# Earlier preparation of the first four experts in the ViT tower kernel: row buffers, load order and the split of work between engines

A Trainium2 kernel in raw Bass, reviewed for correctness before it was run.

## The reference

~~~python
import numpy as np
import jax
import jax.numpy as jnp
def _softmax(x, axis=-1):
    return jax.nn.softmax(x, axis=axis)
def _gelu(x):
    return jax.nn.gelu(x, approximate=True)
def _silu(x):
    return jax.nn.silu(x)
def _sigmoid(x):
    return jax.nn.sigmoid(x)
def _layernorm(x, axis=-1, eps=1e-05):
    m = jnp.mean(x, axis=axis, keepdims=True)
    v = jnp.var(x, axis=axis, keepdims=True)
    return (x - m) / jnp.sqrt(v + eps)
def _scatter_add(tgt, idx, src, axis=0):
    return tgt.at[idx].add(src)
def _segment_sum(src, seg, n):
    return jax.ops.segment_sum(src, seg, n)
kernel_name = 'mk_vit_tower_postln_d1_tok_img1024_r4_bcb6dd'
def setup_inputs(seed: int=0):
    np.random.seed(seed)
    _w = jnp.asarray
    def _rec_inputs():
        import jax
        import jax.numpy as jnp
        _rk = jax.random.key(seed)
        x = -0.00016672 + 0.999947 * jax.random.normal(jax.random.fold_in(_rk, 1), (16, 3, 96, 96), jnp.float32)
        return x
    x = _rec_inputs()
    def _L0_tok_setup():
        import jax, jax.numpy as jnp
        import numpy as np
        EMBED_DIM = 256
        IMAGE_SIZE = 96
        CHANNELS = 3
        PATCH = 16
        NUM_PATCHES = (IMAGE_SIZE // PATCH) ** 2
        PATCH_DIM = PATCH * PATCH * CHANNELS
        def _patchify(x, patch):
            B, C, H, W = x.shape
            hp, wp = (H // patch, W // patch)
            x = x.reshape(B, C, hp, patch, wp, patch)
            x = x.transpose(0, 2, 4, 1, 3, 5)
            return x.reshape(B, hp * wp, C * patch * patch)
        key = jax.random.key(seed)
        k_x, k_w, k_b, k_cls, k_pos = jax.random.split(key, 5)
        x = jax.random.normal(k_x, (64, CHANNELS, IMAGE_SIZE, IMAGE_SIZE), dtype=jnp.float32)
        W = jax.random.normal(k_w, (EMBED_DIM, PATCH_DIM), dtype=jnp.float32) / np.sqrt(PATCH_DIM)
        b = jax.random.normal(k_b, (EMBED_DIM,), dtype=jnp.float32) * 0.01
        cls_token = jax.random.normal(k_cls, (1, 1, EMBED_DIM), dtype=jnp.float32)
        pos_embedding = jax.random.normal(k_pos, (1, 1 + NUM_PATCHES, EMBED_DIM), dtype=jnp.float32)
        return {'x': x, 'W': W, 'b': b, 'cls_token': cls_token, 'pos_embedding': pos_embedding}
    _L0_tok_all = _L0_tok_setup()
    _L0_tok_in = {k: v for k, v in _L0_tok_all.items() if k in ('W', 'b', 'cls_token', 'pos_embedding')}
    del _L0_tok_all
    def _L0_attn_setup():
        import jax, jax.numpy as jnp
        import numpy as np
        LN_EPS = 1e-05
        def _layernorm(x, g, b):
            mu = jnp.mean(x, axis=-1, keepdims=True)
            var = jnp.var(x, axis=-1, keepdims=True)
            return (x - mu) * jax.lax.rsqrt(var + LN_EPS) * g + b
        key = jax.random.key(seed)
        B, S, D, H = (2, 512, 256, 16)
        dh = D // H
        r = 48
        r_out = 192
        I = 4 * D
        r_mlp = 128
        ks = jax.random.split(key, 24)
        sc = lambda *sh: 0.02
        inp = {'hidden_states': jax.random.normal(ks[0], (B, S, D), jnp.float32), 'ln1_g': jnp.ones((D,), jnp.float32), 'ln1_b': jnp.zeros((D,), jnp.float32), 'ln2_g': jnp.ones((D,), jnp.float32), 'ln2_b': jnp.zeros((D,), jnp.float32), 'q_U': jax.random.normal(ks[1], (D, H, r), jnp.float32) * 0.02, 'q_V': jax.random.normal(ks[2], (H, r, dh), jnp.float32) * 0.02, 'q_b': jax.random.normal(ks[3], (H, dh), jnp.float32) * 0.02, 'k_U': jax.random.normal(ks[4], (D, H, r), jnp.float32) * 0.02, 'k_V': jax.random.normal(ks[5], (H, r, dh), jnp.float32) * 0.02, 'k_b': jax.random.normal(ks[6], (H, dh), jnp.float32) * 0.02, 'v_U': jax.random.normal(ks[7], (D, H, r), jnp.float32) * 0.02, 'v_V': jax.random.normal(ks[8], (H, r, dh), jnp.float32) * 0.02, 'v_b': jax.random.normal(ks[9], (H, dh), jnp.float32) * 0.02, 'out_U': jax.random.normal(ks[10], (D, r_out), jnp.float32) * 0.02, 'out_V': jax.random.normal(ks[11], (r_out, D), jnp.float32) * 0.02, 'out_b': jnp.zeros((D,), jnp.float32), 'fc1_U': jax.random.normal(ks[12], (D, r_mlp), jnp.float32) * 0.02, 'fc1_V': jax.random.normal(ks[13], (r_mlp, I), jnp.float32) * 0.02, 'fc1_b': jnp.zeros((I,), jnp.float32), 'fc2_U': jax.random.normal(ks[14], (I, r_mlp), jnp.float32) * 0.02, 'fc2_V': jax.random.normal(ks[15], (r_mlp, D), jnp.float32) * 0.02, 'fc2_b': jnp.zeros((D,), jnp.float32)}
        return inp
    _L0_attn_all = _L0_attn_setup()
    _L0_attn_in = {k: v for k, v in _L0_attn_all.items() if k in ('ln1_g', 'ln1_b', 'ln2_g', 'ln2_b', 'q_U', 'q_V', 'q_b', 'k_U', 'k_V', 'k_b', 'v_U', 'v_V', 'v_b', 'out_U', 'out_V', 'out_b', 'fc1_U', 'fc1_V', 'fc1_b', 'fc2_U', 'fc2_V', 'fc2_b')}
    del _L0_attn_all
    def _L0_ffn_setup():
        import jax, jax.numpy as jnp
        import numpy as np
        S, B, D = (256, 2, 256)
        E, TOPK = (15, 3)
        F = 256
        FS = 512
        def _uinit(k, shape, out_dim):
            std = out_dim ** (-0.5)
            return jax.random.uniform(k, shape, jnp.float32, -std, std)
        key = jax.random.key(seed)
        ks = jax.random.split(key, 10)
        return {'x': jax.random.normal(ks[0], (S, B, D), jnp.float32), 'gate_w': jax.random.normal(ks[1], (E, D), jnp.float32) * D ** (-0.5), 'fc1_w': _uinit(ks[2], (E, 2 * F, D), 2 * F), 'fc1_b': _uinit(ks[3], (E, 2 * F), 2 * F), 'geglu_mult': jnp.ones((E, F), jnp.float32), 'fc2_w': _uinit(ks[4], (E, D, F), D), 'fc2_b': _uinit(ks[5], (E, D), D), 's_fc1_w': _uinit(ks[6], (2 * FS, D), 2 * FS), 's_fc1_b': _uinit(ks[7], (2 * FS,), 2 * FS), 's_geglu_mult': jnp.ones((FS,), jnp.float32), 's_fc2_w': _uinit(ks[8], (D, FS), D), 's_fc2_b': _uinit(ks[9], (D,), D)}
    _L0_ffn_all = _L0_ffn_setup()
    _L0_ffn_in = {k: v for k, v in _L0_ffn_all.items() if k in ('gate_w', 'fc1_w', 'fc1_b', 'geglu_mult', 'fc2_w', 'fc2_b', 's_fc1_w', 's_fc1_b', 's_geglu_mult', 's_fc2_w', 's_fc2_b')}
    del _L0_ffn_all
    return {'x': x, 'L0_tok_W': _L0_tok_in['W'], 'L0_tok_b': _L0_tok_in['b'], 'L0_tok_cls_token': _L0_tok_in['cls_token'], 'L0_tok_pos_embedding': _L0_tok_in['pos_embedding'], 'L0_attn_ln1_g': _L0_attn_in['ln1_g'], 'L0_attn_ln1_b': _L0_attn_in['ln1_b'], 'L0_attn_ln2_g': _L0_attn_in['ln2_g'], 'L0_attn_ln2_b': _L0_attn_in['ln2_b'], 'L0_attn_q_U': _L0_attn_in['q_U'], 'L0_attn_q_V': _L0_attn_in['q_V'], 'L0_attn_q_b': _L0_attn_in['q_b'], 'L0_attn_k_U': _L0_attn_in['k_U'], 'L0_attn_k_V': _L0_attn_in['k_V'], 'L0_attn_k_b': _L0_attn_in['k_b'], 'L0_attn_v_U': _L0_attn_in['v_U'], 'L0_attn_v_V': _L0_attn_in['v_V'], 'L0_attn_v_b': _L0_attn_in['v_b'], 'L0_attn_out_U': _L0_attn_in['out_U'], 'L0_attn_out_V': _L0_attn_in['out_V'], 'L0_attn_out_b': _L0_attn_in['out_b'], 'L0_attn_fc1_U': _L0_attn_in['fc1_U'], 'L0_attn_fc1_V': _L0_attn_in['fc1_V'], 'L0_attn_fc1_b': _L0_attn_in['fc1_b'], 'L0_attn_fc2_U': _L0_attn_in['fc2_U'], 'L0_attn_fc2_V': _L0_attn_in['fc2_V'], 'L0_attn_fc2_b': _L0_attn_in['fc2_b'], 'L0_ffn_gate_w': _L0_ffn_in['gate_w'], 'L0_ffn_fc1_w': _L0_ffn_in['fc1_w'], 'L0_ffn_fc1_b': _L0_ffn_in['fc1_b'], 'L0_ffn_geglu_mult': _L0_ffn_in['geglu_mult'], 'L0_ffn_fc2_w': _L0_ffn_in['fc2_w'], 'L0_ffn_fc2_b': _L0_ffn_in['fc2_b'], 'L0_ffn_s_fc1_w': _L0_ffn_in['s_fc1_w'], 'L0_ffn_s_fc1_b': _L0_ffn_in['s_fc1_b'], 'L0_ffn_s_geglu_mult': _L0_ffn_in['s_geglu_mult'], 'L0_ffn_s_fc2_w': _L0_ffn_in['s_fc2_w'], 'L0_ffn_s_fc2_b': _L0_ffn_in['s_fc2_b']}
def reference(x, L0_tok_W, L0_tok_b, L0_tok_cls_token, L0_tok_pos_embedding, L0_attn_ln1_g, L0_attn_ln1_b, L0_attn_ln2_g, L0_attn_ln2_b, L0_attn_q_U, L0_attn_q_V, L0_attn_q_b, L0_attn_k_U, L0_attn_k_V, L0_attn_k_b, L0_attn_v_U, L0_attn_v_V, L0_attn_v_b, L0_attn_out_U, L0_attn_out_V, L0_attn_out_b, L0_attn_fc1_U, L0_attn_fc1_V, L0_attn_fc1_b, L0_attn_fc2_U, L0_attn_fc2_V, L0_attn_fc2_b, L0_ffn_gate_w, L0_ffn_fc1_w, L0_ffn_fc1_b, L0_ffn_geglu_mult, L0_ffn_fc2_w, L0_ffn_fc2_b, L0_ffn_s_fc1_w, L0_ffn_s_fc1_b, L0_ffn_s_geglu_mult, L0_ffn_s_fc2_w, L0_ffn_s_fc2_b):
    import jax
    import jax.numpy as jnp
    def _L0_tok_ref(x, W, b, cls_token, pos_embedding):
        import jax, jax.numpy as jnp
        import numpy as np
        EMBED_DIM = 256
        IMAGE_SIZE = 96
        CHANNELS = 3
        PATCH = 16
        NUM_PATCHES = (IMAGE_SIZE // PATCH) ** 2
        PATCH_DIM = PATCH * PATCH * CHANNELS
        def _patchify(x, patch):
            B, C, H, W = x.shape
            hp, wp = (H // patch, W // patch)
            x = x.reshape(B, C, hp, patch, wp, patch)
            x = x.transpose(0, 2, 4, 1, 3, 5)
            return x.reshape(B, hp * wp, C * patch * patch)
        B = x.shape[0]
        patches = _patchify(x, PATCH)
        tokens = jnp.einsum('bnd,ed->bne', patches, W) + b
        cls = jnp.broadcast_to(cls_token, (B, 1, EMBED_DIM))
        out = jnp.concatenate([cls, tokens], axis=1)
        return out + pos_embedding
    def _L0_attn_ref(hidden_states, ln1_g, ln1_b, ln2_g, ln2_b, q_U, q_V, q_b, k_U, k_V, k_b, v_U, v_V, v_b, out_U, out_V, out_b, fc1_U, fc1_V, fc1_b, fc2_U, fc2_V, fc2_b):
        import jax, jax.numpy as jnp
        import numpy as np
        LN_EPS = 1e-05
        def _layernorm(x, g, b):
            mu = jnp.mean(x, axis=-1, keepdims=True)
            var = jnp.var(x, axis=-1, keepdims=True)
            return (x - mu) * jax.lax.rsqrt(var + LN_EPS) * g + b
        B, S, D = hidden_states.shape
        H, dh = (q_V.shape[0], q_V.shape[2])
        x = _layernorm(hidden_states, ln1_g, ln1_b)
        Q = jnp.einsum('bsd,dhr,hre->bhse', x, q_U, q_V) + q_b[None, :, None, :]
        Pk = jnp.einsum('bsd,dhr->bhsr', x, k_U)
        Pv = jnp.einsum('bsd,dhr->bhsr', x, v_U)
        K = jnp.einsum('bhsr,hrd->bhsd', Pk, k_V) + k_b[None, :, None, :]
        V = jnp.einsum('bhsr,hrd->bhsd', Pv, v_V) + v_b[None, :, None, :]
        scale = 1.0 / jnp.sqrt(jnp.asarray(dh, x.dtype))
        scores = jnp.einsum('bhse,bhte->bhst', Q, K) * scale
        causal = jnp.tril(jnp.ones((S, S), bool))
        scores = jnp.where(causal[None, None], scores, jnp.asarray(-1000000000.0, scores.dtype))
        attn = jax.nn.softmax(scores, axis=-1)
        ctx = jnp.einsum('bhst,bhtd->bhsd', attn, V)
        ctx = ctx.transpose(0, 2, 1, 3).reshape(B, S, D)
        attn_out = ctx @ out_U @ out_V + out_b
        h = hidden_states + attn_out
        x2 = _layernorm(h, ln2_g, ln2_b)
        hmid = jax.nn.gelu(x2 @ fc1_U @ fc1_V + fc1_b, approximate=True)
        mlp_out = hmid @ fc2_U @ fc2_V + fc2_b
        return h + mlp_out
    def _L0_ffn_ref(x, gate_w, fc1_w, fc1_b, geglu_mult, fc2_w, fc2_b, s_fc1_w, s_fc1_b, s_geglu_mult, s_fc2_w, s_fc2_b):
        import jax, jax.numpy as jnp
        import numpy as np
        S, B, D = (256, 2, 256)
        E, TOPK = (15, 3)
        F = 256
        FS = 512
        def _uinit(k, shape, out_dim):
            std = out_dim ** (-0.5)
            return jax.random.uniform(k, shape, jnp.float32, -std, std)
        s, b, d = x.shape
        xt = x.reshape(-1, d)
        T = xt.shape[0]
        logits = xt @ gate_w.T
        scores = jax.nn.softmax(logits, axis=-1)
        topk_w, topk_idx = jax.lax.top_k(scores, TOPK)
        topk_w = topk_w / (jnp.sum(topk_w, axis=-1, keepdims=True) + 1e-20)
        comb = jnp.zeros((T, E), xt.dtype).at[jnp.arange(T)[:, None], topk_idx].add(topk_w)
        h = jnp.einsum('td,efd->etf', xt, fc1_w) + fc1_b[:, None, :]
        xh, g = (h[..., :F], h[..., F:])
        a = jax.nn.gelu(g, approximate=False) * xh * geglu_mult[:, None, :]
        yexp = jnp.einsum('etf,edf->etd', a, fc2_w) + fc2_b[:, None, :]
        y = jnp.einsum('etd,te->td', yexp, comb)
        hs = xt @ s_fc1_w.T + s_fc1_b
        xs, gs = (hs[..., :FS], hs[..., FS:])
        as_ = jax.nn.gelu(gs, approximate=False) * xs * s_geglu_mult
        ys = as_ @ s_fc2_w.T + s_fc2_b
        return (y + ys).reshape(s, b, d)
    h = _L0_tok_ref(x, L0_tok_W, L0_tok_b, L0_tok_cls_token, L0_tok_pos_embedding)
    h = _layernorm(h + _L0_attn_ref(h, L0_attn_ln1_g, L0_attn_ln1_b, L0_attn_ln2_g, L0_attn_ln2_b, L0_attn_q_U, L0_attn_q_V, L0_attn_q_b, L0_attn_k_U, L0_attn_k_V, L0_attn_k_b, L0_attn_v_U, L0_attn_v_V, L0_attn_v_b, L0_attn_out_U, L0_attn_out_V, L0_attn_out_b, L0_attn_fc1_U, L0_attn_fc1_V, L0_attn_fc1_b, L0_attn_fc2_U, L0_attn_fc2_V, L0_attn_fc2_b), axis=-1)
    h = _layernorm(h + _L0_ffn_ref(h, L0_ffn_gate_w, L0_ffn_fc1_w, L0_ffn_fc1_b, L0_ffn_geglu_mult, L0_ffn_fc2_w, L0_ffn_fc2_b, L0_ffn_s_fc1_w, L0_ffn_s_fc1_b, L0_ffn_s_geglu_mult, L0_ffn_s_fc2_w, L0_ffn_s_fc2_b), axis=-1)
    return h
_drawn_inputs = setup_inputs
def setup_inputs(seed=0):
    import zlib
    import numpy as np
    out = dict(_drawn_inputs(seed))
    spreads = {'L0_attn_ln1_g': (1.0, 0.6),
     'L0_attn_ln1_b': (0.0, 0.8),
     'L0_attn_ln2_g': (1.0, 0.6),
     'L0_attn_ln2_b': (0.0, 0.8),
     'L0_attn_out_b': (0.0, 2.0),
     'L0_attn_fc1_b': (0.0, 0.8),
     'L0_attn_fc2_b': (0.0, 2.0),
     'L0_ffn_geglu_mult': (1.0, 0.6),
     'L0_ffn_s_geglu_mult': (1.0, 0.6)}
    factors = {'L0_tok_b': 7.407,
     'L0_attn_q_U': 8.0,
     'L0_attn_q_V': 8.0,
     'L0_attn_q_b': 8.0,
     'L0_attn_k_U': 8.0,
     'L0_attn_k_V': 8.0,
     'L0_attn_k_b': 200.0,
     'L0_attn_v_U': 8.0,
     'L0_attn_v_V': 8.0,
     'L0_attn_v_b': 8.0,
     'L0_attn_out_U': 8.0,
     'L0_attn_out_V': 8.0,
     'L0_attn_fc1_U': 8.0,
     'L0_attn_fc1_V': 8.0,
     'L0_attn_fc2_U': 8.0,
     'L0_attn_fc2_V': 8.0,
     'L0_ffn_fc1_b': 8.0,
     'L0_ffn_s_fc1_b': 8.0}
    for name, (base, spread) in spreads.items():
        noise = np.random.default_rng([zlib.crc32(name.encode()), seed]).standard_normal(out[name].shape)
        drawn = base * np.exp(spread * noise) if base else spread * noise
        out[name] = jnp.asarray(drawn.astype(out[name].dtype))
    for name, factor in factors.items():
        out[name] = (out[name] * factor).astype(out[name].dtype)
    return out
~~~

## The kernel before

This version passed the check below.

Parts that the change does not touch are left out, as marked.

~~~python
from contextlib import ExitStack
import numpy as np
import concourse.bass as bass
from concourse import mybir
F32 = mybir.dt.float32
BF16 = mybir.dt.bfloat16
I32 = mybir.dt.int32
U32 = mybir.dt.uint32
ACT = mybir.ActivationFunctionType
ALU = mybir.AluOpType
AX = mybir.AxisListType
P = 128
B, CH, IMG, PATCH = 16, 3, 96, 16
NPATCH = (IMG // PATCH) ** 2
S = NPATCH + 1
T = B * S
NH = 2
HB = B // NH
HT = T // NH
HP = HB * NPATCH
D = 256
DC = D // P
KP = CH * PATCH * PATCH // P
EC = 256 + B * NPATCH
H, DH, R = 16, 16, 48
HC = P // DH
DV = DH + 1
RB = HC * R // P
COMPOSE = ((0, 0), (1, 0), (2, 1), (3, 2), (1, 1), (2, 2))
HR = HC // 2
R_OUT, RO = 192, 96
R_MLP = 128
FI = 4 * D
FIC = FI // P
E, TOPK, F, FS = 15, 3, 256, 512
NS = FS // F
NE = NS + E
FC = F // P
W1C, W2C = DC * 2 * F, FC * D
WC = W1C + W2C
SHARED_COLS = WC + 3 * FC
G3 = 3
GROUPS = (3, 3, 3, 3, 2, 2)
NG = len(GROUPS)
PAIRS = B // 2
QB = 64
QROWS = QB + S
PSLOT = (1, 2, 4, 5, 0, 3)
TT = 5
LAST = T - (TT - 1) * P
SQ = 32
NQ = P // SQ
QT = HT // NQ
TPAD = TT * P
EPS = 1e-5
OP_BANK = (0, 2)
HM_BANK, Z2_BANK, MO_BANK = 6, 4, 2
SUM_BANK = (6, 7, 5, 4, 3)
WARMS = 9
LOG_COLS = 20
NEWTON = 3
BIG = 3e38
TM = 64
PT = P // TM
NT = ((T * TOPK - E) // TM + E + PT - 1) // PT
NTT = NT * PT
YROWS = NT * P + TOPK * T
NCOPY = NT - E
NOVER = NTT - E
RT_END = 28
NXG = 6
NYS = 4
ROWS_AHEAD = 4
LESS_TO = (3, 7, E)
MULT_POOL, MULT_MLP = 2, 7
EARLY = 8
_v = 0
def _col(n):
    global _v
    _v += n
    return _v - n
C_TOKB, C_POS, C_CLS = _col(DC), _col(DC * S), _col(DC)
C_LN1G, C_LN1B, C_LN2G, C_LN2B = _col(DC), _col(DC), _col(DC), _col(DC)
C_QB, C_KB, C_VB = _col(DC), _col(DC), _col(DC)
C_FC1B, C_RES = _col(FIC), _col(2 * DC)
NVEC = _v
_v = 0
C_ID, C_BLK, C_GRP, C_CAUS, C_ROWS, C_HEAD = _col(P), _col(HR), _col(DC * G3), _col(S), _col(RB * 4), _col(H)
NCST = _v
_v = 0
C_TRI, C_IOTA, C_TILE, C_128E, C_CA = _col(P), _col(P), _col(NTT), _col(E), _col(E)
C_VALID, C_RESET, C_INV = _col(TT * E), _col(TT * E), _col(TOPK * TT)
C_PLACE, C_FIRST = _col(1), _col(TOPK * TT)
C_DST, C_DUMP = _col(TOPK * TT), _col(NT)
NRTE = _v
def vit_tower_kernel(nc, embed, vecs, csts, vrows, ut, out_u, out_v, fc1_u, fc1_v, fc2_u, fc2_v,
                     gate, shared, experts, mults, bias1, rtes, b2, out, comb_dram, x_dram, y_dram):
    ctx = ExitStack()
    with ctx:
        def sb(name, shape, dt=F32):
            return ctx.enter_context(nc.sbuf_tensor(name, shape, dt))
        def sem(name):
            return ctx.enter_context(nc.semaphore(name))
        emb_mem = sb("embed_sb", [P, KP * EC])
        emb = emb_mem[:, :].rearrange("p (k n) -> p k n", k=KP)
        tw_sb, pt_sb = emb[:, :, 0:D], emb[:, :, D:EC]
        pt_mem, tw_mem = emb_mem[:, 0:KP * B * NPATCH], emb_mem[:, KP * B * NPATCH:KP * EC]
        vec = sb("vec_sb", [P, NVEC])
        cst = sb("cst_sb", [P, NCST])
        ident = cst[:, C_ID:C_ID + P]
        ones_t = sb("ones_t", [P, P])
        ones_d = ones_t[:, :]
        spr = sb("spr", [P, NQ * P])
        eps_t = sb("eps_t", [P, 1])
        warm_t = sb("warm_t", [P, WARMS])
        ident_bf = sb("ident_bf", [P, S], BF16)
        caus_bf = sb("caus_bf", [P, HC * S], BF16)
        h0_mem = sb("h0", [P, DC * T])
        h0 = h0_mem[:, :].rearrange("p (c t) -> p c t", c=DC)
        xn_mem = sb("xn", [P, DC * T])
        xn = xn_mem[:, :].rearrange("p (c t) -> p c t", c=DC)
        cT_mem = sb("cT", [P, DC * T])
        cT = cT_mem[:, :].rearrange("p (c t) -> p c t", c=DC)
        h1_mem = sb("h1", [P, DC * T])
        h1 = h1_mem[:, :].rearrange("p (c t) -> p c t", c=DC)
        hs = sb("hs", [P, DC, T])
        wres = sb("wres", [P, E * WC])
        room = [EARLY * WC]
        def within(cols):
            at = room[0]
            room[0] += cols
            assert room[0] <= E * WC
            return wres[:, at:at + cols]
        attn_at = room[0]
        qT, kT, vT = (within(DC * T).rearrange("p (c t) -> p c t", c=DC) for _ in range(3))
        kblk = within(2 * 2 * DC * HR * S).rearrange("p (a u c h s) -> p a u c h s", a=2, u=2, c=DC, h=HR)
        vst = within(2 * DC * 2 * G3 * S).rearrange("p (a c u s) -> p a c u s", a=2, c=DC, u=2)
        assert 3 * DC * RB * D <= room[0] - attn_at
        ut_sb = wres[:, attn_at:attn_at + 3 * DC * RB * D].rearrange("p (i c b d) -> p i c b d", i=3, c=DC, b=RB)
        soft_mem = within(4 * H * S)
        wqkv = within(3 * DC * D).rearrange("p (i c d) -> p i c d", i=3, c=DC)
        h3 = sb("h3", [P, DC, T])
        fac_mem = sb("fac_mem", [P, ROWS_AHEAD * 2 * F])
        vr_sb = fac_mem[:, 0:3 * DC * RB * DH].rearrange("p (i b d) -> p i b d", i=3 * DC, b=RB)
        vx = cT_mem[:, 0:3 * DC * RB * 4 * DH].rearrange("p (i b e d) -> p i b e d", i=3 * DC, b=RB, e=4)
        ou_sb = fac_mem[0:RO, 3 * D:5 * D].rearrange("p (i d) -> p i d", i=2)
        ov_sb = fac_mem[0:RO, 5 * D:7 * D].rearrange("p (i d) -> p i d", i=2)
        wo = sb("wo", [P, DC, D])
        ln_mem = sb("ln_mem", [P, 2 * DC * T])
        xc, sq = (ln_mem[:, i * DC * T:(i + 1) * DC * T].rearrange("p (n c t) -> p n c t", n=NH, c=DC)
                  for i in range(2))
# ... lines 152 to 184 left out
        b2_sb = sb("b2_sb", [NE, D])
        stage_mem = sb("stage", [P, NS * SHARED_COLS])
        stage = stage_mem[:, :].rearrange("p (e n) -> p e n", e=NS)
        mult = sb("mult", [P, E * FC])
        rte = sb("rte", [P, NRTE])
        tri_bf = sb("tri_bf", [P, P], BF16)
        ones_bf = sb("ones_bf", [P, P], BF16)
# ... lines 192 to 229 left out
        f2u_mem = f2u[:, :, :].rearrange("p f r -> p (f r)")
        h3_mem = h3[:, :, :].rearrange("p c t -> p (c t)")
        copy_w1 = [stage_mem[:, 0:W1C], stage_mem[:, WC:WC + W1C], pt_mem[:, NXG * D:NXG * D + W1C],
                   f1v[:, 0:W1C], xn_mem[:, 0:W1C], h0_mem[:, 0:W1C]]
        copy_w2 = [stage_mem[:, W1C:WC], stage_mem[:, WC + W1C:2 * WC], pt_mem[:, NXG * D + W1C:NXG * D + WC],
                   f2u_mem[:, 0:W2C], f2u_mem[:, W2C:2 * W2C], h3_mem[:, 0:W2C]]
        yr = wres[:, 0:TT * TOPK * D].rearrange("p (t k d) -> p t k d", t=TT, k=TOPK)
        def w1(e, c):
            return wres[:, bass.ds(e * WC + c * 2 * F, 2 * F)]
        def w2(e, f):
            return wres[:, bass.ds(e * WC + W1C + f * D, D)]
        def column(i):
            return (i + NCOPY) % NT
        ps = ctx.enter_context(nc.psum_tensor("ps", [P, 8, 512], F32))
        ld_emb = [sem(f"ld_emb{k}") for k in range(KP)]
# ... lines 245 to 247 left out
        ld_mlp = sem("ld_mlp")
        ld_sh = [sem(f"ld_sh{e}") for e in range(NS)]
        ld_w = [sem(f"ld_w{j}") for j in range(EARLY // 2)]
        ld_rte = sem("ld_rte")
        ld_xg = [sem(f"ld_xg{j}") for j in range(NXG)]
        ld_y = [sem(f"ld_y{t}") for t in range(TT)]
# ... lines 254 to 272 left out
        scaled, scaled_a = sem("scaled"), sem("scaled_act")
        ld_row = [sem(f"ld_row{j}") for j in range(ROWS_AHEAD)]
        less_done = sem("less_done")
        xr_mm, xr_out = sem("xr_mm"), sem("xr_out")
# ... lines 277 to 293 left out
            Norm("ln1", 4, 6, steps=("out", "aff")), Norm("ln2", 0, 0, steps=("out",)), Norm("ln3", 0, 2, steps=("aff",)))
        f1u_done, nw_done = sem("f1u_done"), sem("nw_done")
        mean_mm, centred_h0, w_cen = (sem(n) for n in ("mean_mm", "centred_h0", "w_cen"))
        VAR = 384
        def half(t, n):
            return t[:, :, n * HT:(n + 1) * HT]
        def mm(o, w, x, start=True, stop=True):
            return nc.tensor.matmul(o, w, x, start=start, stop=stop)
        def over_pairs(turn):
            for p in range(PAIRS):
                turn(p, p % 2, min(3, PAIRS - 1 - p))
        def keys_block(eng, p, par, u, c):
            return eng.tensor_tensor(
                kblk[:, par, u, c],
                kT[:, c, bass.ds(p * (2 * S) + u * S, S)].unsqueeze(1).to_broadcast([P, HR, S]),
                cst[:, C_BLK:C_BLK + HR].unsqueeze(2).to_broadcast([P, HR, S]), ALU.mult)
        def after(eng, semaphore, count):
            if not (isinstance(count, int) and count == 0):
                eng.wait_ge(semaphore, count)
        def shared_units(unit):
            for k in range(2 * NS * FC):
                unit(k, k % 4, k // FC % NS, k // (NS * FC))
        def expert_here(eng, e):
            eng.wait_ge(ld_w[e // 2 % (EARLY // 2)], 32 * (e // EARLY) + (16 if e == E - 1 else 32))
        def less_first(pool, e):
            expert_here(pool, e)
            pool.wait_ge(ld_row[e % ROWS_AHEAD], 16 * (e // ROWS_AHEAD + 1))
            row = fac_mem[:, e % ROWS_AHEAD * 2 * F:(e % ROWS_AHEAD + 1) * 2 * F]
            for c in range(DC):
                nc.gpsimd.tensor_tensor(w1(e, c), w1(e, c), row, ALU.subtract).then_inc(less_done, 1)
        def all_scaled(eng):
            eng.wait_ge(scaled, FC * (NS + MULT_POOL))
            eng.wait_ge(scaled_a, FC * (E - MULT_POOL))
        def rows_written(eng):
            for j in range(NYS):
                eng.wait_ge(st_y[j], 16 * ((NT - 1 - j) // NYS + 1))
            eng.wait_ge(y2_mm, NT)
        def read_rows(eng, t):
            rows = P if t < TT - 1 else LAST
            at = NT * P + t * P * TOPK
            eng.dma_start(yr[0:rows, t], y_dram[at:at + rows * TOPK, :].rearrange("(r k) d -> r k d", k=TOPK)) \
                .then_inc(ld_y[t], 16)
        PROJ_BANK = (4, 5, 6, 7, 0, 1, 4, 5, 6, 7, 4, 5)
        block = ctx.enter_context(nc.Block())
        @block.sync
        def _(sp):
            for k in range(KP):
                sp.dma_start(emb[:, k], embed[:, k]).then_inc(ld_emb[k], 16)
            sp.dma_start(vec[:, :], vecs).then_inc(ld_vec, 16)
            sp.dma_start(cst[:, :], csts).then_inc(ld_cst, 16)
            sp.dma_start(fac_mem[:, 0:3 * DC * RB * DH], vrows).then_inc(ld_vr, 16)
            for i in range(3):
                sp.dma_start(wres[:, attn_at + i * DC * RB * D:attn_at + (i + 1) * DC * RB * D], ut[:, i]) \
                    .then_inc(ld_qkv[i], 16)
            sp.dma_start(ou_sb[:, :], out_u).then_inc(ld_out, 16)
            sp.dma_start(ov_sb[:, :], out_v).then_inc(ld_out, 16)
            sp.dma_start(f1u[:, :], fc1_u).then_inc(ld_mlp, 16)
            sp.dma_start(f1v[:, :], fc1_v).then_inc(ld_mlp, 16)
            sp.dma_start(f2u[:, :], fc2_u).then_inc(ld_mlp, 16)
            sp.dma_start(f2v[:, :], fc2_v).then_inc(ld_mlp, 16)
            sp.dma_start(gw[:, :], gate).then_inc(ld_mlp, 16)
            sp.dma_start(b2_sb[:, :], b2).then_inc(ld_mlp, 16)
            for e in range(NS):
                sp.dma_start(stage[:, e], shared[:, e]).then_inc(ld_sh[e], 16)
            sp.dma_start(mult[:, :], mults).then_inc(ld_rte, 16)
            sp.dma_start(rte[:, :], rtes).then_inc(ld_rte, 16)
            def load_expert(e):
                if e >= EARLY and e % 2 == 0:
                    expert_here(sp, e - EARLY)
                sp.dma_start(wres[:, e * WC:(e + 1) * WC], experts[e * P:(e + 1) * P, :]) \
                    .then_inc(ld_w[e // 2 % (EARLY // 2)], 16)
            def load_row(e):
                if e >= ROWS_AHEAD:
                    sp.wait_ge(less_done, DC * (e - ROWS_AHEAD + 1))
                sp.dma_start(fac_mem[:, e % ROWS_AHEAD * 2 * F:(e % ROWS_AHEAD + 1) * 2 * F],
                             experts[e * P:e * P + 1, 0:2 * F].to_broadcast([P, 2 * F])) \
                    .then_inc(ld_row[e % ROWS_AHEAD], 16)
            for e in range(EARLY):
                load_expert(e)
            sp.wait_ge(cmp_mm, 4)
            for e in range(ROWS_AHEAD):
                load_row(e)
            sp.wait_ge(ct_mm, PAIRS)
            for e in range(EARLY, E):
                load_expert(e)
                if EARLY + 2 <= e < EARLY + 5:
                    load_row(e - EARLY - 2 + ROWS_AHEAD)
            for e in range(ROWS_AHEAD + 3, E):
                load_row(e)
            def store_rows(lo, hi):
                full = min(hi, TT - 1)
                sp.dma_start(x_dram[lo * P:full * P, :].rearrange("(t p) d -> p t d", p=P),
                             rows_st[:, lo:full]).then_inc(st_x, 16)
            sp.wait_ge(xr_out, 1)
            store_rows(0, 2)
            sp.wait_ge(xr_out, 2)
            store_rows(2, 4)
            sp.wait_ge(xr_out, 3)
            sp.dma_start(x_dram[(TT - 1) * P:T, :], rows_st[0:LAST, TT - 1]).then_inc(st_x, 16)
            sp.wait_ge(less_done, DC * E)
            sp.dma_start(wres[0:1, :].rearrange("p (e n) -> p e n", e=E)[:, :, 0:2 * F],
                         bias1.rearrange("(o e) n -> o e n", o=1)).then_inc(ld_rte, 16)
            sp.wait_ge(comb_done, 2)
            for q in range(4):
                rows = comb_dram.rearrange("e (t q c) -> e t q c", q=4, c=32)[:, :, q, :]
                sp.dma_start(rows, combT[32 * q:32 * q + NE, :, :]).then_inc(st_comb, 16)
            sp.wait_ge(st_comb, 64)
            sp.dma_start(comb17[:, :], comb_dram[:, 0:T]).then_inc(ld_c17, 16)
            sp.wait_ge(own_done, 1)
            all_scaled(sp)
            for k in range(NCOPY):
                e = sp.value_load(owner_i[0:1, NT + k:NT + k + 1], min_val=0, max_val=E - 1)
# ... lines 406 to 420 left out
        def _(pool):
            def stage_keys(p, par):
                if not (isinstance(p, int) and p < 2):
                    pool.wait_ge(s_mm, p - 1)
                for u, c in ((0, 0), (0, 1)):
                    keys_block(nc.gpsimd, p, par, u, c).then_inc(staged, 1)
            def stage_values(p, par):
                if isinstance(p, int):
                    pool.wait_ge(vt_done, 2 if p < PAIRS // 2 else 4)
                if not (isinstance(p, int) and p < 2):
                    pool.wait_ge(v_mm, p - 1)
                for c in range(DC):
                    for u in range(2):
                        pool.tensor_tensor(
                            vst[:, par, c, u].rearrange("p (r s) -> p r s", r=G3),
                            vT[:, c, bass.ds(p * (2 * S) + u * S, S)].unsqueeze(1).to_broadcast([P, G3, S]),
                            cst[:, C_GRP + c * G3:C_GRP + (c + 1) * G3].unsqueeze(2).to_broadcast([P, G3, S]),
                            ALU.mult).then_inc(v_staged, 1)
            pool.wait_ge(ld_cst, 16)
            pool.wait_ge(ld_vr, 16)
            for b in range(RB):
                nc.gpsimd.tensor_tensor(
                    vx[:, :, b], vr_sb[:, :, b].unsqueeze(2).to_broadcast([P, 3 * DC, 4, DH]),
                    cst[:, C_ROWS + 4 * b:C_ROWS + 4 * b + 4].unsqueeze(1).unsqueeze(3).to_broadcast([P, 3 * DC, 4, DH]),
                    ALU.mult).then_inc(vx_done, 1)
            pool.wait_ge(k_done, 2)
            stage_keys(0, 0)
            stage_keys(1, 1)
            stage_values(0, 0)
            stage_values(1, 1)
            stage_keys(2, 0)
            def turn(p, par, ahead):
                if ahead >= 3:
                    stage_keys(p + 3, 1 - par)
                if ahead >= 2:
                    stage_values(p + 2, par)
                if isinstance(p, int) and p == 0:
                    pool.wait_ge(k_done, 4)
                    pool.wait_ge(vt_done, 4)
            over_pairs(turn)
            def times_mult(w, factors):
                for f in range(FC):
                    pool.tensor_scalar(w[:, f * D:(f + 1) * D], w[:, f * D:(f + 1) * D],
                                       factors[:, f:f + 1], None, ALU.mult).then_inc(scaled, 1)
            def shared_mult(e):
                pool.wait_ge(ld_sh[e], 16)
                times_mult(stage[:, e, W1C:WC], stage[:, e, WC + 2 * FC:WC + 3 * FC])
            def expert_mult(e):
                expert_here(pool, e)
                times_mult(wres[:, e * WC + W1C:(e + 1) * WC], mult[:, e * FC:(e + 1) * FC])
            def sums(n):
                pool.wait_ge(op_done, DC * (n + 1))
                pool.tensor_tensor(half(hs, n), xc[:, n], half(h1, n), ALU.add).then_inc(sum_done, 1)
            pool.wait_ge(cmp_mm, 5)
            for c in range(DC):
                pool.tensor_scalar(f1u[:, c], f1u[:, c], vec[:, C_LN2G + c:C_LN2G + c + 1], None, ALU.mult) \
                    .then_inc(f1u_done, 1)
            shared_mult(0)
            for c in range(DC):
                pool.wait_ge(op_done, c + 1)
                nc.gpsimd.tensor_tensor(sq[:, 0, c], h1[:, c, 0:HT], h1[:, c, 0:HT], ALU.mult).then_inc(ln2.sq, 1)
            sums(0)
            shared_mult(1)
            pool.wait_ge(ld_rte, 32)
            pool.tensor_copy(tri_bf[:, :], rte[:, C_TRI:C_TRI + P]).then_inc(tri_done, 1)
            pool.wait_ge(ln2.out, DC)
            for e in range(LESS_TO[0]):
                less_first(pool, e)
            pool.wait_ge(ln2.rs, 2)
            sums(1)
            for e in range(LESS_TO[0], LESS_TO[1]):
                less_first(pool, e)
            pool.wait_ge(ln3.rs, 1)
            for e in range(LESS_TO[1], LESS_TO[2]):
                less_first(pool, e)
            for e in range(MULT_POOL):
                expert_mult(e)
            def gather(i):
                if i >= NXG:
                    pool.wait_ge(xt_mm, i - NXG + 1)
                pool.indirect_dma_start(
                    out=xg[:, i % NXG], out_offset=None, in_=x_dram[:, :],
                    in_offset=bass.IndirectOffsetOnAxis(ap=gather_i[:, column(i):column(i) + 1], axis=0),
                ).then_inc(ld_xg[i % NXG], 16)
            def scatter(i):
                if i == 0:
                    pool.wait_ge(idx_done, 2)
                pool.wait_ge(ys_done, i + 1)
                pool.indirect_dma_start(
                    out=y_dram[:, :],
                    out_offset=bass.IndirectOffsetOnAxis(ap=dest_i[:, column(i):column(i) + 1], axis=0),
                    in_=ys[:, i % NYS], in_offset=None,
                ).then_inc(st_y[i % NYS], 16)
            pool.wait_ge(idx_done, 1)
            pool.wait_ge(st_x, 48)
            for i in range(NXG):
                gather(i)
            for i in range(NT):
# ... lines 519 to 525 left out
        def _(act):
# ... lines 527 to 622 left out
            def expert_mult(e, f):
                expert_here(act, e)
                at = e * WC + W1C + f * D
                nc.scalar.activation(wres[:, at:at + D], wres[:, at:at + D], ACT.Copy,
                                     scale=mult[:, e * FC + f:e * FC + f + 1]).then_inc(scaled_a, 1)
            act.wait_ge(ld_rte, 32)
            def mlp_gelu(g):
                f = g % FIC
# ... lines 631 to 633 left out
            for g in range(NH * FIC):
                mlp_gelu(g)
                if 2 <= g < 2 + FC * (MULT_MLP - MULT_POOL):
                    expert_mult(MULT_POOL + (g - 2) // FC, g % FC)
                if g == 1:
                    squares(ln2, 1, half(h1, 1), op_done, True)
                if g == 11:
                    squares(ln3, 0, half(hs, 0), mo_done, True)
            warm(ACT.Sqrt)
            squares(ln3, 1, half(hs, 1), mo_done, True)
            std(ln3, 1)
            warm(ACT.Gelu)
# ... lines 646 to 653 left out
            def unit(k, u, e, n):
# ... lines 655 to 658 left out
                nc.scalar.activation(gel[:, j], ps[:, 4 + 2 * j, 0:HT], ACT.Gelu,
                                     bias=stage[:, e, WC + j:WC + j + 1]).then_inc(gel_done, 1)
                if k in (1, 2, 3):
                    rows_out(k - 1)
                if 3 <= k < 7:
                    for e in range(MULT_MLP + 2 * (k - 3), MULT_MLP + 2 * (k - 2)):
                        for f in range(FC):
                            expert_mult(e, f)
# ... lines 667 to 719 left out
        def _(dve):
# ... lines 721 to 735 left out
            nc.vector.tensor_copy(caus_bf[:, :].rearrange("p (h s) -> p h s", h=HC),
                                  cst[:, C_CAUS:C_CAUS + S].unsqueeze(1).to_broadcast([P, HC, S])).then_inc(init_done, 1)
            for u in range(2):
                nc.vector.tensor_copy(v3[:, u, :, DH], cst[0:G3 * S, C_HEAD:C_HEAD + H]).then_inc(init_done, 1)
            dve.wait_ge(ld_vec, 16)
            pos = vec[:, C_POS:C_POS + DC * S].rearrange("p (c s) -> p c s", c=DC)
            for c in range(DC):
                hv = h0[:, c, :].rearrange("p (b s) -> p b s", b=B)
                nc.vector.tensor_scalar(hv[:, :, 0], pos[:, c, 0:1].to_broadcast([P, B]),
                                        vec[:, C_CLS + c:C_CLS + c + 1], None, ALU.add).then_inc(emb_done, 1)
            for n in range(NH):
                for c in range(DC):
                    dve.wait_ge(emb_mm, 2 * n + c + 1)
                    hv = h0[:, c, :].rearrange("p (b s) -> p b s", b=B)
                    nc.vector.scalar_tensor_tensor(
                        hv[:, n * HB:(n + 1) * HB, 1:S],
                        ps[:, 2 * n + c, 0:HP].rearrange("p (b s) -> p b s", b=HB),
                        vec[:, C_TOKB + c:C_TOKB + c + 1],
                        pos[:, c, 1:S].unsqueeze(1).to_broadcast([P, HB, NPATCH]),
                        ALU.add, ALU.add).then_inc(emb_done, 1)
            def centre(n):
                dve.wait_ge(mean_mm, n + 1)
                nc.vector.tensor_tensor(
                    xc[:, n], half(h0, n),
                    ps[:, 6 + n, 0:HT].unsqueeze(1).to_broadcast([P, DC, HT]),
                    ALU.subtract).then_inc(centred_h0, 1)
            def centre_biases():
                dve.wait_ge(mean_mm, NH + 1)
                nc.vector.tensor_tensor(
                    res_b[:, :, :], vec[:, C_RES:C_RES + 2 * DC].rearrange("p (c v) -> p c v", c=DC),
                    ps[:, 3, 0:2].unsqueeze(1).to_broadcast([P, DC, 2]), ALU.subtract).then_inc(centred_h0, 1)
            def centre_weights():
                dve.wait_ge(ld_out, 32)
# ... lines 769 to 772 left out
                nc.vector.scalar_tensor_tensor(
                    ov_sb[:, :, :], w_sum[0:RO, 0:2].unsqueeze(2).to_broadcast([RO, 2, D]), -1.0 / D, ov_sb[:, :, :],
                    ALU.mult, ALU.add).then_inc(w_cen, 1)
                dve.wait_ge(w_cen, 2)
                nc.vector.scalar_tensor_tensor(
                    f2v[:, :], w_sum[:, 2:3].to_broadcast([P, D]), -1.0 / D, f2v[:, :],
                    ALU.mult, ALU.add).then_inc(w_cen, 1)
            def spread_out(ln, n):
                return ps[:, ln.banks[n]:ln.banks[n] + 2, 0:2 * QT]
            def by_bank(x):
                return x.rearrange("p (b t) -> p b t", b=2)
            def inverse_std(ln, n):
                dve.wait_ge(ln.sd, 1 if ln is ln3 else n + 1)
# ... lines 786 to 832 left out
            def by_head(par):
                return ps[0:QROWS, 2 * par:2 * par + 2, 0:HC * S].rearrange("p c (h s) -> p c h s", h=HC)
            def maxima(p, par):
                dve.wait_ge(s_mm, p + 1)
                nc.vector.tensor_reduce(mx[0:QROWS, par].rearrange("p (c h) -> p c h", c=DC), by_head(par),
                                        AX.X, ALU.max).then_inc(s_max, 1)
            def centred(p, par):
# ... lines 840 to 842 left out
                nc.vector.tensor_tensor(
                    dsc[0:QROWS, par].rearrange("p (c h) s -> p c h s", c=DC), by_head(par),
                    mx[0:QROWS, par].rearrange("p (c h) -> p c h", c=DC).unsqueeze(3)
                    .to_broadcast([QROWS, DC, HC, S]), ALU.subtract).then_inc(s_cen, 1)
            def key_block(p, par):
                if not (isinstance(p, int) and p < 2):
# ... lines 849 to 868 left out
            def context(p):
# ... lines 870 to 875 left out
                nc.vector.tensor_tensor(
                    cx[0:QROWS], sums[:, :, 0:DH],
                    rsm[0:QROWS, par].unsqueeze(2).to_broadcast([QROWS, H, DH]), ALU.mult).then_inc(cx_done, 1)
            def turn(p, par, ahead):
                if ahead >= 3:
# ... lines 881 to 894 left out
            def mlp_out(n):
                for c in range(DC):
                    dve.wait_ge(mo_mm, 2 * n + c + 1)
                    nc.vector.scalar_tensor_tensor(
                        hs[:, c, n * HT:(n + 1) * HT], ps[:, MO_BANK + c, 0:HT], res_b[:, c, 1:2],
                        hs[:, c, n * HT:(n + 1) * HT], ALU.add, ALU.add).then_inc(mo_done, 1)
            def z1_out(n):
                dve.wait_ge(z1_mm, n + 1)
# ... lines 903 to 916 left out
            def scale_h3(n):
                dve.wait_ge(ln3.bc, n + 1)
                for c in range(DC):
                    nc.vector.tensor_tensor(by_bank(h3[:, c, n * HT:(n + 1) * HT]), by_bank(hs[:, c, n * HT:(n + 1) * HT]),
                                            spread_out(ln3, n), ALU.mult).then_inc(ln3.aff, 1)
            scale_h3(0)
# ... lines 923 to 929 left out
            def select():
# ... lines 931 to 939 left out
                for t in range(TT):
                    nc.vector.match_replace(rep[:, t], top[:, t], lg[:, t], -BIG).then_inc(top_done, 1)
                dve.wait_ge(ld_rte, 32)
                dve.wait_ge(top_done, 2 * TT + 1)
                nc.vector.scalar_tensor_tensor(
                    mask[:, 0:TT], rep[:, :, 0:E], -BIG / 2,
                    rte[:, C_VALID:C_VALID + TT * E].rearrange("p (t e) -> p t e", t=TT),
                    ALU.is_lt, ALU.mult).then_inc(mask_done, 1)
            def order():
                dve.wait_ge(mask_done, 1)
                nc.vector.tensor_tensor_scan(rank[:, :], rte[:, C_RESET:C_RESET + TT * E], flat, 0.0,
                                             ALU.mult, ALU.add).then_inc(rt, 1)
            def softmax_start():
                link(nc.vector.tensor_tensor(lg[:, :, 0:E], lg[:, :, 0:E], top[:, :, 0:1].to_broadcast([P, TT, E]),
                                             ALU.subtract))
            def softmax_end():
# ... lines 956 to 960 left out
                link(nc.vector.tensor_tensor(lg[:, :, 0:E], lg[:, :, 0:E],
                                             g2[:, :].unsqueeze(2).to_broadcast([P, TT, E]), ALU.mult))
                dve.wait_ge(gt, 5)
                link(nc.vector.tensor_tensor(rep[:, :, 0:E], lg[:, :, 0:E], mask[:, 0:TT], ALU.mult))
            def weigh():
# ... lines 966 to 971 left out
                dve.wait_ge(gt, 9)
                nc.vector.tensor_tensor(comb[:, :, NS:NE], rep[:, :, 0:E],
                                        g1[:, :].unsqueeze(2).to_broadcast([P, TT, E]), ALU.mult).then_inc(comb_done, 1)
                dve.wait_ge(comb_done, 1)
                nc.vector.transpose(combT[:, :, :].rearrange("p t c -> p (t c)"),
                                    comb[:, :, :].rearrange("p t c -> p (t c)")).then_inc(comb_done, 1)
            def choose_weights():
                pick_of(1, comb[:, :, NS:NE])
                dve.wait_ge(rt, RT_END + TOPK)
                reduce_pick(1, pick_done)
# ... lines 982 to 991 left out
            def slots():
# ... lines 993 to 996 left out
                nc.vector.tensor_tensor(slot[:, :].rearrange("p (t e) -> p t e", t=TT),
                                        posn[:, 0:TT * E].rearrange("p (t e) -> p t e", t=TT),
                                        rte[:, C_128E:C_128E + E].unsqueeze(1).to_broadcast([P, TT, E]),
                                        ALU.add).then_inc(rt, 1)
                dve.wait_ge(rt, 3)
# ... lines 1002 to 1009 left out
                dve.wait_ge(rt, 7)
                nc.vector.scalar_tensor_tensor(far, before, float(TM), rte[:, C_CA:C_CA + E],
                                               ALU.mult, ALU.add).then_inc(rt, 1)
                dve.wait_ge(rt, 8)
                nc.vector.scalar_tensor_tensor(
                    jump[:, :].rearrange("p (t e) -> p t e", t=TT),
                    posn[:, 0:TT * E].rearrange("p (t e) -> p t e", t=TT), TM - 0.5,
                    far.unsqueeze(1).to_broadcast([P, TT, E]), ALU.is_gt, ALU.mult).then_inc(rt, 1)
                dve.wait_ge(rt, 9)
                nc.vector.tensor_tensor(slot[:, :], slot[:, :], jump[:, :], ALU.add).then_inc(rt, 1)
                dve.wait_ge(rt, 10)
                nc.vector.tensor_tensor(jump[:, :], slot[:, :], flat, ALU.mult).then_inc(rt, 1)
            def choose():
# ... lines 1023 to 1026 left out
                dve.wait_ge(rt, 15)
                nc.vector.tensor_tensor(pick_i[:, 0], picked[:, 0], rte[:, C_INV:C_INV + TOPK * TT],
                                        ALU.add).then_inc(rt, 1)
                dve.wait_ge(rt, 16)
# ... lines 1031 to 1043 left out
            def groups_hot():
                dve.wait_ge(rt, 22)
                nc.vector.tensor_tensor(hot_tile[:, :, :], place[:, 0].unsqueeze(2).to_broadcast([P, nq, NT]),
                                        rte[:, C_TILE:C_TILE + NT].unsqueeze(1).to_broadcast([P, nq, NT]),
                                        ALU.is_equal).then_inc(rt, 1)
                dve.wait_ge(rt, 23)
                nc.vector.tensor_scalar(hot_val[:, :, 0], hot_tile[:, :, :], rte[:, C_PLACE:C_PLACE + 1], None,
                                        ALU.mult).then_inc(rt, 1)
                for v, of in ((1, C_FIRST), (2, C_DST)):
                    nc.vector.tensor_tensor(hot_val[:, :, v], hot_tile[:, :, :],
                                            rte[:, of:of + nq].unsqueeze(2).to_broadcast([P, nq, NT]),
                                            ALU.mult).then_inc(rt, 1)
            def places_hot(k):
                nc.vector.tensor_tensor(hot[:, k * TT:(k + 1) * TT],
                                        place[:, 1, k * TT:(k + 1) * TT].unsqueeze(2).to_broadcast([P, TT, P]),
                                        rte[:, C_IOTA:C_IOTA + P].unsqueeze(1).to_broadcast([P, TT, P]),
                                        ALU.is_equal).then_inc(hot_done, 1)
# ... lines 1061 to 1116 left out
            def add_input(n):
                for c in range(DC):
                    dve.wait_ge(y_mm, 2 * FC * NS - 4 * (1 - n))
                    nc.vector.tensor_tensor(hs[:, c, n * HT:(n + 1) * HT], ps[:, 2 * n + c, 0:HT],
                                            h3[:, c, n * HT:(n + 1) * HT], ALU.add).then_inc(y_done, 1)
# ... lines 1122 to 1169 left out
        def _(pe):
# ... lines 1171 to 1448 left out
            def down(k, u, e, n):
                j = u % 2
                pe.wait_ge(t1_done, k + 1)
                if k % 4 == 0:
                    pe.wait_ge(scaled, FC * NS)
                for c in range(DC):
                    last = mm(ps[:, 2 * n + c, 0:HT], stage[:, e, W1C + j * D + c * P:W1C + j * D + (c + 1) * P],
                              a_sh[:, u], k % 4 == 0, k % 4 == 3)
                last.then_inc(y_mm, 1)
            def unit(k, u, e, n):
                j = u % 2
                if k % 2 == 0 and n == 0:
                    pe.wait_ge(ld_sh[e], 16)
                if k == 1:
                    pe.wait_ge(hm_done, NH * FIC)
# ... lines 1464 to 1514 left out
            def first(i):
# ... lines 1516 to 1518 left out
                if i == 0:
                    pe.wait_ge(ld_rte, 48)
                    all_scaled(pe)
                if i == E:
# ... lines 1523 to 1586 left out
def kernel(**inputs):
# ... lines 1588 to 1644 left out
    arrays["rtes"] = np.concatenate([
        p < np.arange(P)[None, :], np.tile(np.arange(P), (P, 1)), np.tile(np.arange(NTT), (P, 1)),
        np.tile(TM * (NOVER + e_), (P, 1)), np.tile(-TM * (NOVER + 1 + e_), (P, 1)),
        np.repeat(np.arange(TT)[None, :] * P + p < T, E, axis=1), np.tile(np.tile(e_ > 0, TT), (P, 1)),
        np.where(token < T, 0, 2 * NTT * TM), p, np.tile(P * (q_ % TT), (P, 1)),
        np.tile(P + q_ // TT, (P, 1)), P * np.arange(NT)[None, :] + p], axis=1).astype(f32)
# ... lines 1651 to 1653 left out
    args = [nc.dram_tensor(k, v.shape, F32, kind="ExternalInput").ap() for k, v in arrays.items()]
    out = nc.dram_tensor("out", (T, D), F32, kind="ExternalOutput").ap()
    comb_dram = nc.dram_tensor("comb_dram", (NE, TPAD), F32, kind="Internal").ap()
    x_dram = nc.dram_tensor("x_dram", (T, D), F32, kind="Internal").ap()
    y_dram = nc.dram_tensor("y_dram", (YROWS, D), F32, kind="Internal").ap()
# ... lines 1659 to 1662 left out
~~~

## The change

The change uses GpSimd's idle time before attention to subtract the broadcast first row from the first-layer weights of experts 0 to 3. Their rows land in `hs` and `h3`, which are idle that early, and their loads move ahead of the shared weights and routing tables. Rows 4 to 7 then take the four slots of `fac_mem` once the factors there are spent, so eight rows are available before any slot is reused. With less subtraction left for later, GpSimd takes five experts' multiplier scaling instead of two, relieving ScalarE during the MLP.

~~~diff
--- before.py
+++ after.py
@@ -70,10 +70,10 @@
 RT_END = 28
 NXG = 6
 NYS = 4
 ROWS_AHEAD = 4
-LESS_TO = (3, 7, E)
-MULT_POOL, MULT_MLP = 2, 7
+LESS_TO = (4, 7, 11, E)
+MULT_POOL, MULT_MLP = 5, 7
 EARLY = 8
 _v = 0
 def _col(n):
     global _v
@@ -123,8 +123,9 @@
         cT = cT_mem[:, :].rearrange("p (c t) -> p c t", c=DC)
         h1_mem = sb("h1", [P, DC * T])
         h1 = h1_mem[:, :].rearrange("p (c t) -> p c t", c=DC)
         hs = sb("hs", [P, DC, T])
+        hs_mem = hs[:, :, :].rearrange("p c t -> p (c t)")
         wres = sb("wres", [P, E * WC])
         room = [EARLY * WC]
         def within(cols):
             at = room[0]
@@ -314,12 +315,17 @@
             for k in range(2 * NS * FC):
                 unit(k, k % 4, k // FC % NS, k // (NS * FC))
         def expert_here(eng, e):
             eng.wait_ge(ld_w[e // 2 % (EARLY // 2)], 32 * (e // EARLY) + (16 if e == E - 1 else 32))
+        def row_of(e):
+            j = e % ROWS_AHEAD
+            if e < ROWS_AHEAD:
+                return (hs_mem, h3_mem)[j // 2][:, j % 2 * 2 * F:(j % 2 + 1) * 2 * F]
+            return fac_mem[:, j * 2 * F:(j + 1) * 2 * F]
         def less_first(pool, e):
             expert_here(pool, e)
             pool.wait_ge(ld_row[e % ROWS_AHEAD], 16 * (e // ROWS_AHEAD + 1))
-            row = fac_mem[:, e % ROWS_AHEAD * 2 * F:(e % ROWS_AHEAD + 1) * 2 * F]
+            row = row_of(e)
             for c in range(DC):
                 nc.gpsimd.tensor_tensor(w1(e, c), w1(e, c), row, ALU.subtract).then_inc(less_done, 1)
         def all_scaled(eng):
             eng.wait_ge(scaled, FC * (NS + MULT_POOL))
@@ -352,34 +358,36 @@
             sp.dma_start(f2u[:, :], fc2_u).then_inc(ld_mlp, 16)
             sp.dma_start(f2v[:, :], fc2_v).then_inc(ld_mlp, 16)
             sp.dma_start(gw[:, :], gate).then_inc(ld_mlp, 16)
             sp.dma_start(b2_sb[:, :], b2).then_inc(ld_mlp, 16)
-            for e in range(NS):
-                sp.dma_start(stage[:, e], shared[:, e]).then_inc(ld_sh[e], 16)
-            sp.dma_start(mult[:, :], mults).then_inc(ld_rte, 16)
-            sp.dma_start(rte[:, :], rtes).then_inc(ld_rte, 16)
             def load_expert(e):
                 if e >= EARLY and e % 2 == 0:
                     expert_here(sp, e - EARLY)
                 sp.dma_start(wres[:, e * WC:(e + 1) * WC], experts[e * P:(e + 1) * P, :]) \
                     .then_inc(ld_w[e // 2 % (EARLY // 2)], 16)
             def load_row(e):
-                if e >= ROWS_AHEAD:
+                if e >= 2 * ROWS_AHEAD:
                     sp.wait_ge(less_done, DC * (e - ROWS_AHEAD + 1))
-                sp.dma_start(fac_mem[:, e % ROWS_AHEAD * 2 * F:(e % ROWS_AHEAD + 1) * 2 * F],
-                             experts[e * P:e * P + 1, 0:2 * F].to_broadcast([P, 2 * F])) \
+                sp.dma_start(row_of(e), experts[e * P:e * P + 1, 0:2 * F].to_broadcast([P, 2 * F])) \
                     .then_inc(ld_row[e % ROWS_AHEAD], 16)
-            for e in range(EARLY):
+            for e in range(ROWS_AHEAD):
+                load_expert(e)
+                load_row(e)
+            for e in range(NS):
+                sp.dma_start(stage[:, e], shared[:, e]).then_inc(ld_sh[e], 16)
+            sp.dma_start(mult[:, :], mults).then_inc(ld_rte, 16)
+            sp.dma_start(rte[:, :], rtes).then_inc(ld_rte, 16)
+            for e in range(ROWS_AHEAD, EARLY):
                 load_expert(e)
             sp.wait_ge(cmp_mm, 4)
-            for e in range(ROWS_AHEAD):
+            for e in range(ROWS_AHEAD, 2 * ROWS_AHEAD):
                 load_row(e)
             sp.wait_ge(ct_mm, PAIRS)
             for e in range(EARLY, E):
                 load_expert(e)
                 if EARLY + 2 <= e < EARLY + 5:
-                    load_row(e - EARLY - 2 + ROWS_AHEAD)
-            for e in range(ROWS_AHEAD + 3, E):
+                    load_row(e - 2)
+            for e in range(EARLY + 3, E):
                 load_row(e)
             def store_rows(lo, hi):
                 full = min(hi, TT - 1)
                 sp.dma_start(x_dram[lo * P:full * P, :].rearrange("(t p) d -> p t d", p=P),
@@ -442,8 +450,10 @@
                 nc.gpsimd.tensor_tensor(
                     vx[:, :, b], vr_sb[:, :, b].unsqueeze(2).to_broadcast([P, 3 * DC, 4, DH]),
                     cst[:, C_ROWS + 4 * b:C_ROWS + 4 * b + 4].unsqueeze(1).unsqueeze(3).to_broadcast([P, 3 * DC, 4, DH]),
                     ALU.mult).then_inc(vx_done, 1)
+            for e in range(LESS_TO[0]):
+                less_first(pool, e)
             pool.wait_ge(k_done, 2)
             stage_keys(0, 0)
             stage_keys(1, 1)
             stage_values(0, 0)
@@ -483,16 +493,16 @@
             shared_mult(1)
             pool.wait_ge(ld_rte, 32)
             pool.tensor_copy(tri_bf[:, :], rte[:, C_TRI:C_TRI + P]).then_inc(tri_done, 1)
             pool.wait_ge(ln2.out, DC)
-            for e in range(LESS_TO[0]):
+            for e in range(LESS_TO[0], LESS_TO[1]):
                 less_first(pool, e)
             pool.wait_ge(ln2.rs, 2)
             sums(1)
-            for e in range(LESS_TO[0], LESS_TO[1]):
+            for e in range(LESS_TO[1], LESS_TO[2]):
                 less_first(pool, e)
             pool.wait_ge(ln3.rs, 1)
-            for e in range(LESS_TO[1], LESS_TO[2]):
+            for e in range(LESS_TO[2], LESS_TO[3]):
                 less_first(pool, e)
             for e in range(MULT_POOL):
                 expert_mult(e)
             def gather(i):
~~~

## The check

The check is the build for the chip, then a run in the instruction-level simulator with its race detector on. The run must end, and the outputs must be finite and agree with the reference within bounds. The ways it can end:

A. it passes
B. a data race: two accesses to the same memory (SBUF, PSUM or DRAM) that nothing orders, a PSUM bank conflict among them
C. a semaphore race: a wait that different increments can meet, or an increment or clear that is not ordered with a wait and can change what the wait sees
D. deadlock or hang: instructions wait on each other for ever, whether the build finds the cycle, the simulator stops, or the run times out
E. NaN or inf turns up in an output or on the way
F. wrong values: finite, but they differ from the reference by more than the check allows
G. a read of memory that was never written or still holds another tile's data, or an access out of bounds
H. the build refuses the kernel: no space, an operand or instruction that the hardware rules do not allow, or a check of the builder such as low-precision accumulation
I. the chip stops the program with an error

## The review, before the run

**Row memory.** `row_of(e)` puts rows 0 and 1 in `hs_mem[:, 0:1024]` and rows 2 and 3 in `h3_mem[:, 0:1024]`. Both tensors have DC*T = 1184 columns, so the slices fit.
- The visible overwrite of `hs` is `sums(0)`, later on Pool and behind its wait for `op_done`.
- The visible overwrite of `h3` is `scale_h3`, far downstream of Pool's `sum_done`.
- No early use of either tensor appears in the shown code. An alias in the omitted declarations would be a data race.

**`fac_mem`.** Rows 4 to 7 overwrite `vr_sb`, `ou_sb` and `ov_sb` behind `sp.wait_ge(cmp_mm, 4)`, the guard the old rows 0 to 3 used. Row 8 reuses row 4's slot behind `less_done >= 2*(8-3) = 10`, which means experts 0 to 4 are finished. Row 14 waits for 22, experts 0 to 10. These are right.

**Weights.** Experts 0 to 3 occupy `wres` columns 0 to 6143. The attention scratch starts at EARLY*WC = 12288, so the early in-place subtraction does not touch it.

**Semaphore `ld_row`.** This place deserves the least trust. Rows 0 and 4 both add 16 to `ld_row[0]`; rows 1/5, 2/6 and 3/7 share the other three. Pool's `less_first(0)` waits for 16 and then reads row 0.

Before, `load_row(4)` waited for `less_done >= 2`. That proved Pool had passed its wait for row 0. Now the condition is `if e >= 2 * ROWS_AHEAD`, so rows 4 to 7 have only `cmp_mm >= 4` in front of them.

The compositions need `vx_done`, but Pool issues the `vx` products before `less_first(0)`. Nothing visible makes `cmp_mm` depend on `less_done` or on the arrival of rows 0 to 3. Row 4 can therefore be issued while row 0 is in flight and Pool still waits for 16.

The Trainium skill's page "DMA: Bandwidth & Descriptors" says a DMA's increments arrive per engine, and that two in-flight DMAs sharing a semaphore can fill a wait early. Being on one queue is no substitute for the completion wait. A wait for 16 on such a shared semaphore could thus be met by a mixture of both transfers. Separate destinations protect the data slots, not the count.

The code guards this elsewhere: `load_expert` calls `expert_here(sp, e - EARLY)` before adding to a used `ld_w`. `load_row` lost its equivalent for rows 4 to 7.

One escape remains. The fourth composition could sit in the omitted TensorE program behind a wait for Pool's `staged`, or depend on DVE work behind such a wait. Pool now stages after `less_first(3)`, so that would order everything. Composing the output projection before attention is the more natural placement.

**Other load semaphores.** Experts 0 to 7 fill four `ld_w` semaphores to 32 each. Later expert loads still wait for the previous pair. `ld_sh` and `ld_rte` move in issue order only; `ld_rte` reaches 32, and its third increment still follows `less_done >= 30`.

**Deadlock.** The four early subtractions need only loads issued before SP's first wait. Pool's ranges are 0–3, 4–6, 7–10 and 11–14. Rows 8, 9 and 10 need experts 4, 5 and 6 finished, all in the second range. Row 11 needs expert 7, and row 14 needs expert 10. ScalarE's MLP scaling uses experts 5 and 6, already among the early loads. No cycle is visible.

**Scaling counts.** Pool gives 4 shared plus 5*2 expert increments, 14 = FC*(NS+MULT_POOL). ScalarE does experts 5 and 6 at g = 2 to 5 and experts 7 to 14 at k = 3 to 6, 20 = FC*(E-MULT_POOL). The `f` parity is right, and shared scaling still precedes expert scaling, so TensorE's wait for 4 holds.

**Build and numerics.** No allocation is added, `h3_mem` exists before `row_of` runs, and the arithmetic per element is unchanged.

Chances: A 24%, B 8%, C 61%, D 3%, E 1%, F 1%, G 1%, H 1%, I 0%.

Forecast: C

## The result

The version failed with a semaphore race.

~~~text
SemaphoreRace: SP (I-90) increments semaphore 196:ld_row1 from 16 to 32 and is not ordered after Pool (I-315)'s wait for it >= 16, which can be met by SP (I-75) (incremented it to 16) and also by this update: on hardware the wait may pass after either.
~~~

## The repair

A later version passed the same check. Against the failing version:

~~~diff
--- before.py
+++ after.py
@@ -65,19 +65,19 @@
 NT = ((T * TOPK - E) // TM + E + PT - 1) // PT
 NTT = NT * PT
 YROWS = NT * P + TOPK * T
 NCOPY = NT - E
 NOVER = NTT - E
 RT_END = 28
 NXG = 6
 NYS = 4
 ROWS_AHEAD = 4
-LESS_TO = (4, 7, 11, E)
+LESS_TO = (3, 6, 10, E)
 MULT_POOL, MULT_MLP = 5, 7
 EARLY = 8
 _v = 0
 def _col(n):
     global _v
     _v += n
     return _v - n
 C_TOKB, C_POS, C_CLS = _col(DC), _col(DC * S), _col(DC)
 C_LN1G, C_LN1B, C_LN2G, C_LN2B = _col(DC), _col(DC), _col(DC), _col(DC)
@@ -359,19 +359,19 @@
             sp.dma_start(f2v[:, :], fc2_v).then_inc(ld_mlp, 16)
             sp.dma_start(gw[:, :], gate).then_inc(ld_mlp, 16)
             sp.dma_start(b2_sb[:, :], b2).then_inc(ld_mlp, 16)
             def load_expert(e):
                 if e >= EARLY and e % 2 == 0:
                     expert_here(sp, e - EARLY)
                 sp.dma_start(wres[:, e * WC:(e + 1) * WC], experts[e * P:(e + 1) * P, :]) \
                     .then_inc(ld_w[e // 2 % (EARLY // 2)], 16)
             def load_row(e):
-                if e >= 2 * ROWS_AHEAD:
+                if e >= ROWS_AHEAD:
                     sp.wait_ge(less_done, DC * (e - ROWS_AHEAD + 1))
                 sp.dma_start(row_of(e), experts[e * P:e * P + 1, 0:2 * F].to_broadcast([P, 2 * F])) \
                     .then_inc(ld_row[e % ROWS_AHEAD], 16)
             for e in range(ROWS_AHEAD):
                 load_expert(e)
                 load_row(e)
             for e in range(NS):
                 sp.dma_start(stage[:, e], shared[:, e]).then_inc(ld_sh[e], 16)
             sp.dma_start(mult[:, :], mults).then_inc(ld_rte, 16)
~~~

## Which parts matter

Each of these was run through the same check:

- only the part of the repair at lines 74 to 74 (from `LESS_TO = (4, 7, 11, E)`) of the failing version: failed with a semaphore race, as before
- only the part of the repair at lines 368 to 368 (from `if e >= 2 * ROWS_AHEAD:`) of the failing version: passed the check

## Why

Rows 1 and 5 share one semaphore: `load_row` ends in `.then_inc(ld_row[e % ROWS_AHEAD], 16)`, and with `ROWS_AHEAD = 4` both add 16 to `ld_row1`. In `less_first(1)`, Pool waits for `16 * (e // ROWS_AHEAD + 1)`, which is 16 and is meant to stand for row 1 alone.

The version before allowed row 5 only after a wait on `less_done`. The change raised that condition to `if e >= 2 * ROWS_AHEAD`, because rows 4 to 7 now have destinations of their own in `fac_mem`. That protects the data slots, but the wait had a second job: it also proved that Pool had passed its wait for the earlier row on the same semaphore. Without it, the only wait in front of rows 4 to 7 on SP's queue is `sp.wait_ge(cmp_mm, 4)`, and the run shows that this does not order row 5 after Pool's wait for row 1.

The instruction numbers agree with this reading if each DMA and each wait takes one number. Counting from `load_row(1)` as I-75:
- experts and rows 2 and 3 are I-76 to I-79;
- the two shared loads are I-80 and I-81, `mult` and `rte` I-82 and I-83;
- experts 4 to 7 are I-84 to I-87, the `cmp_mm` wait I-88;
- row 4 is I-89 and row 5 is I-90.

Row 5 therefore takes `ld_row1` from 16 to 32 while nothing orders it after Pool's wait for 16. That is the message.

The line that cures it is `if e >= ROWS_AHEAD:`, which passed the check by itself. Row 5 now waits for `less_done >= DC * (5 - 4 + 1)`, which is 4. Pool raises `less_done` by `DC` = 2 per expert, in order, when each subtraction completes. A count of 4 means experts 0 and 1 are finished, so Pool has passed its wait for row 1, and row 1 had landed. Rows 4, 6 and 7 wait for 2, 6 and 8 in the same way. This is a real ordering, not a silenced check.

No deadlock comes with it when `LESS_TO` starts at 4. Experts 0 to 3 are subtracted before attention, and their loads precede SP's first `less_done` wait.

The line `LESS_TO = (3, 6, 10, E)` has nothing to do with the fault. Alone it still failed, because experts 0 to 2 stay in the early range and row 5 still lacks the guard. In the full repair expert 3 moves behind `pool.wait_ge(ln2.out, DC)`, so row 7 waits until then. No timing is shown to say what this gains or costs.

The evidence does not settle why the detector named `ld_row1` rather than `ld_row0`, which rows 0 and 4 share. It may be the order of detection, or an ordering in lines left out. It also does not show what the outputs would have been.

## On a chip

It could do harm: the Trainium skill's page "DMA: Bandwidth & Descriptors" says that when two DMAs in flight share a semaphore, increments from the later one can satisfy a wait meant for the earlier one, and reports stale partitions measured on trn2. Here Pool could subtract a row 1 in `hs` that has not wholly landed, but only if row 1 is still in flight when row 5's increments arrive. Row 1 is issued well before row 5 and SP's `cmp_mm` wait lies between them, so how often that would happen is not shown.

## The review in hindsight

The deciding step was to ask what else the removed wait had proved: "Separate destinations protect the data slots, not the count." The review saw that `load_row` lost its guard for rows 4 to 7 and compared it with `load_expert`, which keeps `expert_here(sp, e - EARLY)` before adding again to a used `ld_w`. It listed rows 1/5 among the four pairs; the tool named that pair, while the worked example used 0/4.

Its reservation was an escape through the TensorE lines left out: the fourth composition might have stood behind Pool's staging. The visible lines could not close that. The run does, for row 5 and Pool's wait for row 1: `cmp_mm >= 4` does not order them. The letter and the mechanism were both right.

## What to carry to other kernels

When a change gives transfers separate buffers and drops a wait for that reason, check what else the wait ordered. Where two loads add to one semaphore and a wait on it, meant for the first alone, is all that shows the waiter that the first has landed, the second increment needs to be ordered after that wait or after the first load's completion, even if their destinations differ. Look for a completion count from the consumer, such as `less_done` here, between the two issues; being issued later on the same queue is not enough.
